# A change to a kernel

A Trainium2 kernel in raw Bass. Each change is traced through the code before it is run; then its result is given, and at the end why.

## The inputs

From the reference program:

~~~python
kernel_name = 'mk_adaln_ffn_d2_seqx_r2_0e5e32'
~~~

The reference program's inputs, by name, type and shape:

~~~text
x: float32 [32, 128, 1024]
itok_B_1_198: int32 [32]
itok_B_0_6: int32 [32]
L0_cond_weights: float32 [200, 128, 128]
L0_ffn_gate_w: float32 [64, 1024]
L0_ffn_wg: float32 [64, 1024, 384]
L0_ffn_wu: float32 [64, 1024, 384]
L0_ffn_wd: float32 [64, 384, 1024]
L1_cond_W: float32 [1024, 1024]
L1_cond_A: float32 [8, 16, 1024]
L1_cond_Bm: float32 [8, 1024, 16]
L1_cond_scalings: float32 [8]
L1_ffn_base_w: float32 [1024, 1024]
L1_ffn_base_b: float32 [1024]
L1_ffn_router_w: float32 [8, 1024]
L1_ffn_router_b: float32 [8]
L1_ffn_lora_A: float32 [8, 1024, 16]
L1_ffn_lora_B: float32 [8, 16, 1024]
~~~

## The kernel

This version passes the check below. Parts that the changes do not touch are left out, as marked.

~~~python
from contextlib import ExitStack
import concourse.bass as bass
from concourse import mybir
F32 = mybir.dt.float32
F32R = mybir.dt.float32r
BF16 = mybir.dt.bfloat16
I32 = mybir.dt.int32
ALU = mybir.AluOpType
ACT = mybir.ActivationFunctionType
AX_X = mybir.AxisListType.X
P = 128
NB = 32
D = 1024
E = 64
I = 384
CAP = 256
TOK = NB * P
NA = 8
R = 16
NX = D + NA + NA * R
CG = [(0, 392), (392, 784), (784, NX)]
MW = NX + 2 * R
XA = [784, NX + R]
ORD = [8, 0, 1, 2, 3, 4, 5, 6, 7]
UN = 1536
# ... lines 26 to 35 left out
        self.eng, self.sem, self.n = eng, sem, 0
# ... lines 37 to 42 left out
def adaln_ffn_kernel(nc, x, cond, adap, w0, gate_w, wg, wu, wd, W, A, Bm, scal,
                     base_w, base_b, router_w, router_b, lora_A, lora_B, out):
# ... lines 45 to 47 left out
    yd = nc.dram_tensor("yd", (TOK + P, D), F32, kind="Internal").ap()
    yd4 = yd.rearrange("t (f s) -> (t f) s", f=4)
    wdr = nc.dram_tensor("wdr", (TOK + P, E), F32, kind="Internal").ap()
    acc = nc.dram_tensor("accd", (TOK + P, D), F32, kind="Internal").ap()
    tab = nc.dram_tensor("tabd", (E * NB + 1, P), F32, kind="Internal").ap()
    tab_v = tab[0:E * NB, :].rearrange("(e i) t -> i e t", i=NB)
    atd = nc.dram_tensor("atd", (NA * P, 2 * P), F32, kind="Internal").ap()
    m8d = nc.dram_tensor("m8d", (3 * P, NX), F32, kind="Internal").ap()
    with ExitStack() as ctx:
        def sb(name, shape, dt, stack=None):
            return (stack or ctx).enter_context(nc.sbuf_tensor(name, shape, dt))
        def sem(name):
            return ctx.enter_context(nc.semaphore(name))
        ps = ctx.enter_context(nc.psum_tensor("ps", [P, 8, 512], F32))
        def bank(b, a=0, z=512, p=P):
            return ps[0:p, b, a:z]
# ... lines 64 to 78 left out
        laR = sb("laR", [P, 8, NA, R], F32)
        bmR = sb("bmR", [P, 8, NA, R], F32)
        moe = ExitStack()
        raw = sb("raw", [P, NRAW, UN], F32, moe)
        rt0 = ExitStack()
        wall = sb("wall", [P, 16, P], F32, rt0)
        yrow = sb("yrow", [P, NY, D], F32, rt0)
        rt0.close()
        hH = sb("hH", [P, 3, CAP], F32R, moe)
        hL = sb("hL", [P, 3, CAP], F32R, moe)
        ot = sb("ot", [P, 2, D], F32, moe)
        Wg = sb("Wg", [P, 2, 2, E], F32, moe)
        tokf = sb("tokf", [P, 4, 2], F32, moe)
        tq = sb("tq", [P, 4, 4, 2], F32, moe)
        idx4 = sb("idx4", [P, 4, 8], I32, moe)
        gu = sb("gu", [P, 2, CAP], F32, moe)
        sil = sb("sil", [P, CAP], F32, moe)
        prod = sb("prod", [P, CAP], F32, moe)
        G = sb("G", [P, 2, 2, P], F32, moe)
        Gj = sb("Gj", [P, 2, P], F32, moe)
        cnt = sb("cnt", [P, 2], F32, moe)
        yts = ExitStack()
        sb("ygap0", [P, 432], F32, yts)
        xkA = sb("xkA", [P, 1, D], F32, yts)
        sb("ygap1", [P, 80], F32, yts)
        yTH = sb("yTH", [P, 2, 8, 2 * P], F32R, yts)
        sb("ygap2", [P, 6 * UN - UN - 4096], F32, yts)
        xkB = sb("xkB", [P, 3, D], F32, yts)
        yTL = sb("yTL", [P, 2, 8, 2 * P], F32R, yts)
# ... lines 108 to 113 stand in the diff
        xt = sb("xt", [P, 4, D], F32, rt)
        gHL = sb("gHL", [P, 8, 2 * E], F32R, rt)
        lgt = sb("lgt", [P, 2, 2 * P], F32, rt)
        eye2 = sb("eye2", [P, E], F32, rt)
        gw = raw[0:E, 0, 0:D]
        gwp = raw[0:E, 1, 0:D]
        zrow = sb("zrow", [P, 256], F32, rt)
        macc = sb("macc", [P, NB + 1, E], BF16, rt)
        mask = sb("mask", [P, 4, E], BF16, rt)
        lgs = sb("lgs", [P, 4, E], F32, rt)
        top8 = sb("m8", [P, 4, 8], F32, rt)
        condi = sb("condi", [P, NB], I32, rt)
        adi = sb("adi", [P, NB], I32, rt)
        cidx = sb("cidx", [P, NB], I32, rt)
        pq = sb("pq", [P, 4], F32, rt)
        se = sb("se", [NB2, 2], F32, rt)
        srow = sb("srow", [NB2, CAP], F32, rt)
        c0s = sb("c0s", [NB2, P + 2], BF16, rt)
        oh1 = sb("oh1", [NB2, CAP], BF16, rt)
        oh = sb("oh", [NB2, CAP], BF16, rt)
        sb("rtgap", [P, 96], F32, rt)
        zz = sb("zz", [P, 4, E], F32, rt)
        zr = sb("zr", [P, 4, E], F32, rt)
        eb = sb("eb", [P, 4, E], F32, rt)
        wm = sb("wm", [P, 4, E], F32, rt)
        sm = sb("sm", [P, 4], F32, rt)
        rc = sb("rc", [P, 4], F32, rt)
        e32 = sb("e32", [P, 2, E], F32, rt)
        tacc = sb("tacc", [P, 2, 2 * E], F32, rt)
        tsum = sb("tsum", [P, 2, E], F32, rt)
        ct = sb("ct", [P, 4, P], F32, rt)
        cb = sb("cb", [P, 4, 2 * E], F32, rt)
        wy = sb("wy", [P, NB, E], F32, rt)
        rt.close()
        Xg = sb("Xg", [P, 2, 4, 256], F32, moe)
        XR = sb("XR", [P, 2, 4, 8, 32], F32, moe)
        XX = sb("XX", [P, 2, 8, 2 * CAP], F32R, moe)
        moe.close()
        x1 = sb("x1", [P, 6, D], F32)
        MH = sb("MH", [P, 8, MW], F32R)
# ... lines 154 to 159 stand in the diff
        BH = sb("BH", [P, 8, NX], F32R, pre)
        BL = sb("BL", [P, 8, NX], F32R, pre)
        pre.close()
        def xin(i):
            n = i // 4
            if i % 4 < NS or n == NB // 4 - 1:
                return xt[:, i % 4, :]
            return (xkB, xkC, xkA)[n // 3][:, n % 3, :]
        ar, lb, arp = x1[:, 4, :], x1[:, 5, :], x1[:, 1, :]
        def xq(t):
            return (bmR if t % 2 else laR)[:, :, :, :].rearrange("p q a r -> p (q a r)")
        def wr(k):
            return x1[:, 2 + k % 2, :].rearrange("p (q d) -> p q d", q=8)
        xT = sb("xT", [P, 8, 8, P], F32R)
        m8 = sb("m8a", [P, 2, NX], F32R)
        lbH = sb("lbH", [P, D], F32R)
        lbL = sb("lbL", [P, D], F32R)
        bias = sb("bias", [P, D], F32)
        rb = sb("rb", [P, NA], F32)
        xas = sb("xas", [P, P], F32)
        xaS = sb("xaS", [P, P], F32R)
        lg2 = sb("lg2", [P, NA], F32)
# ... lines 182 to 186 left out
        e2 = sb("e2", [P, 2, NA], F32)
        g2 = sb("g2", [P, NA], F32)
        sm2 = sb("sm2", [P, 2], F32)
        gate = sb("gate", [P, NA], F32)
# ... lines 191 to 193 left out
        osb = sb("osb", [P, 3, D], F32)
# ... lines 195 to 202 left out
        d_small, d_bc, d_gw, d_la = sem("d_small"), sem("d_bc"), sem("d_gw"), sem("d_la")
# ... lines 204 to 209 left out
        d_wy = sem("d_wy")
        s_c0, s_oh, s_g0, s_rc = sem("s_c0"), sem("s_oh"), sem("s_g0"), sem("s_rc")
        s_lgc = sem("s_lgc")
        d_w = [sem(f"d_w{i}") for i in range(8)]
        WG = [(b, b + 1) for b in range(4)] + [(b, b + 7) for b in range(4, NB, 7)]
        wgroup = {b: g for g, (lo, hi) in enumerate(WG) for b in range(lo, hi)}
        s_pc, s_cst, s_cidx, s_dv, s_zr = sem("s_pc"), sem("s_cst"), sem("s_cidx"), sem("s_dv"), sem("s_zr")
        s_gt, s_gh, s_gl = sem("s_gt"), sem("s_gh"), sem("s_gl")
        s_Y, s_yr, s_yq, s_T, s_yh, s_yl = sem("s_Y"), sem("s_yr"), sem("s_yq"), sem("s_T"), sem("s_yh"), sem("s_yl")
        s_lt, s_lte, s_lg = sem("s_lt"), sem("s_lte"), sem("s_lg")
        s_z, s_e, s_wy, s_mask, s_cum = sem("s_z"), sem("s_e"), sem("s_wy"), sem("s_mask"), sem("s_cum")
        s_cte, s_cb, s_idx = sem("s_cte"), sem("s_cb"), sem("s_idx")
        d_raw = [sem(f"d_raw{i}") for i in range(NRAW)]
        s_H, s_L, s_up, s_dn = sem("s_H"), sem("s_L"), sem("s_up"), sem("s_dn")
        s_tq, s_f, s_c2, s_gs = sem("s_tq"), sem("s_f"), sem("s_c2"), sem("s_gs")
        s_hh, s_hl = sem("s_hh"), sem("s_hl")
        s_x0, s_h0 = sem("s_x0"), sem("s_h0")
        s_sl, s_hp, s_out, s_tok, s_wc = sem("s_sl"), sem("s_hp"), sem("s_out"), sem("s_tok"), sem("s_wc")
        d_g = [sem(f"d_g{i}") for i in range(2)]
        d_xg = [sem(f"d_xg{i}") for i in range(2)]
# ... lines 230 to 236 stand in the diff
        d_ab, d_bi = sem("d_ab"), sem("d_bi")
        d_x1 = [sem(f"d_x1{i}") for i in range(6)]
        d_xq = [sem(f"d_xq{i}") for i in range(2)]
        s_xr, s_arp = sem("s_xr"), sem("s_arp")
        d_o = [sem(f"d_o{i}") for i in range(3)]
        s_at, s_ath, s_atl, s_lbh, s_lbl = sem("s_at"), sem("s_ath"), sem("s_atl"), sem("s_lbh"), sem("s_lbl")
        s_xh, s_xl = sem("s_xh"), sem("s_xl")
        s_xa, s_xat, s_xah, s_xal = sem("s_xa"), sem("s_xat"), sem("s_xah"), sem("s_xal")
        d_at, d_m8, s_xc, s_k8 = sem("d_at"), sem("d_m8"), sem("s_xc"), sem("s_k8")
        d_ga = [sem(f"d_ga{i}") for i in range(2)]
        d_gm = [sem(f"d_gm{i}") for i in range(2)]
        s_mz, s_xz = sem("s_mz"), sem("s_xz")
        s_mm, s_z2, s_e2, s_mg, s_mt, s_mth, s_mtl = [sem(n) for n in ("s_mm", "s_z2", "s_e2", "s_mg", "s_mt", "s_mth", "s_mtl")]
        s_lo, s_fin, s_pb, s_pad = sem("s_lo"), sem("s_fin"), sem("s_pb"), sem("s_pad")
        units, pos = [], {}
        def stream(kinds, e):
            for k in kinds:
                pos[(k, e)] = len(units)
                units.append((k, e))
        for e in range(E):
            stream(["gA", "uA", "gB", "uB", "dA", "dB"] if e else ["gA", "gB", "uA", "uB", "dA", "dB"], e)
        def unit_src(n):
            k, e = units[n]
            h = 0 if k[1] == "A" else 1
            if k[0] == "d":
                return wd[e].rearrange("(j p) h -> p j h", p=P)[:, :, h * 512:(h + 1) * 512]
            v = (wg if k[0] == "g" else wu)[e].rearrange("(p k) i -> p k i", k=8)
            return v[:, 4 * h:4 * h + 4, :]
        def unit_dst(n):
            j = 3 if units[n][0][0] == "d" else 4
            return raw[:, n % NRAW, :].rearrange("p (j c) -> p j c", j=j)
        def wait_retired(eng, n):
            k, e = units[n]
            if k[0] == "d":
# ... lines 271 to 277 stand in the diff
        @block.sync
        def _(eng):
            def load_t(i):
                eng.dma_start(xin(i), x_r[i * P:(i + 1) * P, :]).then_inc(d_x[i % 4], 16)
            eng.dma_start(condi[:, :], bcast(cond, NB)).then_inc(d_small, 16)
            load_t(0)
            eng.dma_start(gw, gate_w).then_inc(d_gw, 16)
            load_t(1)
            eng.dma_start(adi[:, :], bcast(adap, NB)).then_inc(d_bc, 16)
            load_t(2)
            for a in range(NA):
                eng.dma_start(scp[R * a:R * a + R, :],
                              scal[a:a + 1].rearrange("(a n) -> a n", a=1).to_broadcast([R, 1])).then_inc(d_bc, 16)
            def load_unit(n):
                if n >= NRAW:
                    eng.wait_ge(s_L, n - NRAW + 1)
                if n < NRAW:
                    k = units[n][0]
                    v = (wg if k[0] == "g" else wu)[0].rearrange("(f a h j) i -> j h a f i", f=4, a=32, h=2)
                    f0 = 0 if k[1] == "A" else 2
# ... lines 298 to 326 left out
            for n in range(len(units)):
# ... lines 328 to 332 left out
                    eng.wait_ge(d_xg[1], 16)
                load_unit(n)
                if n == 1:
                    for k in range(KEEP):
                        store_kept(k)
                if n == NRAW + 1:
                    for k in range(KEEP, NB // 4):
                        store_kept(k)
                if n >= 100 and n % 4 == 0 and n < 100 + 4 * NA:
                    e = (n - 100) // 4
                    with nc.allow_non_contiguous_dma(reason="64-byte rows"):
                        eng.dma_start(laR[:, :, e, :],
                                      lora_A[e].rearrange("(q p) r -> p q r", p=P)).then_inc(d_la, 16)
                        eng.dma_start(bmR[:, :, e, :],
                                      Bm[e].rearrange("(q p) r -> p q r", p=P)).then_inc(d_la, 16)
            def load_w(k):
                with nc.allow_non_contiguous_dma(reason="128-byte runs"):
                    for f in range(4):
                        c = f * 256 + 32 * k
# ... lines 352 to 373 stand in the diff
                eng.wait_ge(s_ml, 1)
                for h in range(3):
                    eng.dma_start(m8d[h * P:(h + 1) * P, :], (ML if h == 1 else MH)[:, 7, 0:NX].bitcast(F32))\
                       .then_inc(d_m8, 16)
            def store_at():
                eng.wait_ge(s_atl, 2)
                for h, T in enumerate((MH, ML)):
                    eng.dma_start(atd[:, h * P:(h + 1) * P].rearrange("(a p) c -> p a c", p=P),
                                  T[:, 6, 0:D].rearrange("p (a c) -> p a c", a=NA).bitcast(F32)).then_inc(d_at, 16)
            store_m8()
            for k in range(2, 8):
                eng.wait_ge(s_wl, k)
                load_w(k)
                if k == 4:
                    store_at()
            def load_x(t):
                eng.dma_start(x1[:, t % 6, :], acc[t * P:(t + 1) * P, :]).then_inc(d_x1[t % 6], 16)
            eng.wait_ge(d_sc, 32 * E)
            load_x(0)
            load_x(1)
            eng.wait_ge(s_wl, 8)
# ... lines 395 to 404 left out
            eng.wait_ge(s_wl, 9)
            load_x(3)
            eng.wait_ge(s_m, 9)
            eng.dma_start(bias[:, :], bcast(base_b, D)).then_inc(d_bi, 16)
            eng.dma_start(rb[:, :], bcast(router_b, NA)).then_inc(d_bi, 16)
# ... lines 410 to 413 left out
            for t in range(4, NB + 6):
# ... lines 415 to 417 left out
                if t < NB:
                    eng.dma_start(x1[:, t % 6, :], acc[t * P:(t + 1) * P, :]).then_inc(d_x1[t % 6], 16)
# ... lines 420 to 422 left out
            for n, g in enumerate((2, 0, 1)):
                a, z = CG[g][0], min(CG[g][1], D)
# ... lines 425 to 429 left out
        def _(eng):
# ... lines 431 to 434 left out
            eng.affine_select(out=ident[:, :], in_=ident[:, :], compare_op=ALU.not_equal, fill=1.0,
                              base=0, pattern=[[-1, P]], channel_multiplier=1)
            eng.affine_select(out=tri[:, :], in_=tri[:, :], compare_op=ALU.is_ge, fill=0.0,
                              base=0, pattern=[[1, P]], channel_multiplier=-1)
            eng.iota(pf[:, :], [[0, 1]], base=0, channel_multiplier=1, allow_small_or_imprecise_dtypes=True)
            eng.iota(slot[:, :], [[P, 2]], base=0, channel_multiplier=1, allow_small_or_imprecise_dtypes=True)
            eng.iota(dum[:, :], [[0, 1]], base=TOK, channel_multiplier=1, allow_small_or_imprecise_dtypes=True)
            eng.iota(e32[:, :, :], [[0, 2], [NB, E]], base=0, channel_multiplier=0,
# ... lines 443 to 451 left out
            eng.affine_select(out=comp[:, :], in_=comp[:, :], compare_op=ALU.is_ge, fill=0.0,
                              base=-1, pattern=[[-1, P]], channel_multiplier=1)
            eng.iota(srow[:, :], [[1, CAP]], base=0, channel_multiplier=0,
# ... lines 455 to 538 left out
            eng.wait_ge(s_m, 9)
# ... lines 540 to 546 left out
            for t in range(NB):
                eng.wait_ge(d_x1[t % 6], 16 * (t // 6 + 1))
                eng.tensor_tensor(x1[:, t % 6, :], x1[:, t % 6, :], bias[:, :], ALU.add).then_inc(s_pb, 1)
# ... lines 550 to 553 left out
        def _(eng):
# ... lines 555 to 664 left out
            def up(e):
                eng.wait_ge(s_vl, 2 * e + 2)
                for b in range(3):
                    n = 3 * e + b
                    if n >= 2:
                        eng.wait_ge(s_gs, n - 1)
# ... lines 671 to 676 left out
                            s, o = (u + 2) % NHL, (k % 4) * I + b * P
                            wh, wl, xx = HR[:, s, o:o + P], LR[:, s, o:o + P], XX[:, e % 2, k, :]
                            if k == 0:
                                eng.matmul(bank(out), wh, xx, start=True, stop=False)
                                eng.matmul(bank(out, 0, CAP), wl, xx[:, 0:CAP], start=False, stop=False)
                            else:
                                eng.matmul(bank(out, 0, CAP), wl, xx[:, 0:CAP], start=False, stop=False)
                                mm = eng.matmul(bank(out), wh, xx, start=False, stop=(k == 7))
                    mm.then_inc(s_up, 1)
            def down(e):
                eng.wait_ge(s_L, pos[("dB", e)] + 1)
                for j in range(3):
                    eng.wait_ge(s_hl, 3 * e + j + 1)
                    for o in range(4):
                        c, h = divmod(o, 2)
                        if j == 0 and e:
                            eng.wait_ge(s_out, 4 * (e - 1) + o + 1)
                        s = (pos[("dA" if h == 0 else "dB", e)] + 2) % NHL
                        for m, (X, Wt) in enumerate([(hH, HR), (hL, HR), (hH, LR)]):
                            mm = eng.matmul(bank(4 + o), X[:, j, c * P:(c + 1) * P], Wt[:, s, j * 512:(j + 1) * 512],
# ... lines 697 to 720 stand in the diff
            for e in range(E):
                up(e)
                down(e)
            turn_b(16)
            eng.wait_ge(s_bl, 18)
            for j in range(9):
                eng.wait_ge(s_wl, j + 1)
                if j >= 2:
                    eng.wait_ge(s_ml, j - 1)
                if j == 1:
                    eng.wait_ge(s_out, 4 * E)
                if j == 3:
                    eng.wait_ge(s_arp, 1)
                    for f in range(2):
                        for r in range(4):
                            q = 4 * f + r
                            mm = eng.transpose(bank(6 + f, r * P, (r + 1) * P), arp[:, q * P:(q + 1) * P], ident[:, :])
                        mm.then_inc(s_at, 1)
                b0 = 3 * (j % 2)
                for q in range(8):
                    for m, (X, Y) in enumerate([(WH, BH), (WH, BL), (WL, BH)]):
# ... lines 742 to 744 left out
                mm.then_inc(s_m, 1)
# ... lines 746 to 763 left out
            def lora(t, groups=(0, 1, 2)):
# ... lines 765 to 768 left out
                for m, (X, Y) in enumerate([(mgH, lbH), (mgH, lbL), (mgL, lbH)]):
                    for g in groups:
                        a, z = CG[g]
                        z = min(z, D)
# ... lines 773 to 832 left out
        def _(eng):
            def evac_y(i):
# ... lines 835 to 838 left out
                eng.activation(yrow[:, i % NY, 0:512].rearrange("q (f j a) -> q f a j", f=2, j=8),
                               bank(0).rearrange("q (f a j) -> q f a j", f=2, j=8), ACT.Copy).then_inc(s_yr, 1)
# ... lines 841 to 844 left out
            def high_y(i, f):
# ... lines 846 to 849 left out
                eng.activation(yTH[:, p % 2, 4 * f:4 * f + 4, c * P:(c + 1) * P],
                               bank(2 + f).rearrange("p (k t) -> p k t", k=4), ACT.Copy).then_inc(s_yh, 1)
            def evac_l(p):
# ... lines 853 to 855 left out
                eng.activation(lgt[:, p % 2, :], bank(4, 0, 2 * P), ACT.Copy).then_inc(s_lte, 1)
            def copy_l(p):
# ... lines 858 to 862 left out
                eng.activation(lgs[:, b:b + 2, :], bank(5, 0, 2 * E).rearrange("p (c e) -> p c e", c=2), ACT.Copy)\
# ... lines 864 to 867 left out
            def copy_c(q):
# ... lines 869 to 872 left out
                eng.activation(ct[:, q % 4, :], bank(6 + q % 2, 0, P), ACT.Copy)
                eng.activation(cb[:, q % 4, :], bank(6 + q % 2, P, 2 * P), ACT.Copy).then_inc(s_cte, 1)
# ... lines 875 to 878 left out
            def share(i):
                eng.wait_ge(s_rc, i + 1)
                eng.activation(wy[:, i, :], wm[:, i % 4, :], ACT.Copy, scale=rc[:, i % 4:i % 4 + 1]).then_inc(s_wy, 1)
# ... lines 882 to 887 left out
            eng.activation(gHL[:, :, 0:E], bank(4).rearrange("p (k e) -> p k e", k=8), ACT.Copy).then_inc(s_gh, 1)
# ... lines 889 to 911 left out
            def split(k, e):
# ... lines 913 to 920 left out
                eng.activation(HR[:, (n + 2) % NHL, :], raw[:, n % NRAW, :], ACT.Copy).then_inc(s_H, 1)
            def spread(e):
# ... lines 923 to 925 left out
                for q in range(4):
                    eng.activation(tq[0:32, e % 4, q, :], tokf[32 * q:32 * q + 32, e % 4, :], ACT.Copy)\
                       .then_inc(s_tq, 1)
                eng.wait_ge(s_tq, 4 * e)
                for f in range(1, 4):
                    eng.activation(tq[32 * f:32 * f + 32, e % 4, :, :], tq[0:32, e % 4, :, :], ACT.Copy)\
                       .then_inc(s_f, 1)
            def high_0(n):
                eng.wait_ge(s_x0, n + 1)
                c, g = divmod(n, 2)
                eng.activation(XX[:, 0, 4 * g:4 * g + 4, c * P:(c + 1) * P],
                               bank(4 + n).rearrange("p (j t) -> p j t", j=4), ACT.Copy).then_inc(s_h0, 1)
            def high_x(e, c):
# ... lines 939 to 943 left out
                if e >= 2:
                    eng.wait_ge(s_up, 3 * (e - 1))
                eng.activation(XX[:, e % 2, :, c * P:(c + 1) * P].rearrange("p j (q t) -> p q j t", q=4), XR[:, c, :, :, :],
                               ACT.Copy).then_inc(s_vh, 1)
            def copy_2(n):
                eng.wait_ge(s_up, n + 1)
                if n:
                    eng.wait_ge(s_hp, n)
                b0 = 2 * (n % 2)
                eng.activation(gu[:, :, :], ps[:, b0:b0 + 2, CAP:2 * CAP], ACT.Copy).then_inc(s_c2, 1)
            def silu(n):
                eng.wait_ge(s_gs, n + 1)
                eng.activation(sil[:, :], gu[:, 0, :], ACT.Silu).then_inc(s_sl, 1)
            def high_h(n):
                e, b = divmod(n, 3)
                eng.wait_ge(s_hp, n + 1)
                if e:
                    eng.wait_ge(s_dn, 4 * e)
                eng.activation(hH[:, b, :], prod[:, :], ACT.Copy).then_inc(s_hh, 1)
            def result(e, c, h):
                if e:
                    eng.wait_ge(d_sc, 32 * e)
                eng.wait_ge(s_wc, e + 1)
# ... lines 967 to 972 stand in the diff
                    eng.activation(BH[:, :, D:D + NA], bank(0, 0, 64).rearrange("p (q a) -> p q a", q=8), ACT.Copy)\
                       .then_inc(s_bh, 1)
                else:
                    j, f = divmod(n - 1, 2)
                    eng.activation(BH[:, 4 * f:4 * f + 4, j * P:(j + 1) * P],
                                   bank(n % 4).rearrange("p (q n) -> p q n", q=4), ACT.Copy).then_inc(s_bh, 1)
            split("gA", 0)
            split("gB", 0)
            spread(1)
            split("uA", 0)
            split("uB", 0)
            eng.activation(sil[:, 0:1], pf[:, 0:1], ACT.Silu)
            for n in range(4):
                high_0(n)
            split("dA", 0)
            split("dB", 0)
            copy_2(0)
            silu(0)
            high_h(0)
# ... lines 992 to 1003 left out
            high_h(2)
            for k in ("uA", "gB", "uB", "dA"):
                split(k, 1)
            for e in range(1, E):
                if e < E - 2:
                    spread(e + 2)
                for o in range(4):
                    result(e - 1, o // 2, o % 2)
                if e < E - 1:
                    high_x(e + 1, 0)
                    high_x(e + 1, 1)
                split("dB", e)
                copy_2(3 * e)
                silu(3 * e)
                high_h(3 * e)
                if e + 1 < E:
                    split("gA", e + 1)
                copy_2(3 * e + 1)
                silu(3 * e + 1)
# ... lines 1023 to 1055 stand in the diff
                b0 = 3 * (j % 2)
                if k == 8:
                    eng.activation(MH[:, 7, 0:784].rearrange("p (g n) -> p g n", g=2), ps[:, b0:b0 + 2, 0:392], ACT.Copy,
                                   scale=scp[:, 0:1])
                    eng.activation(MH[:, 7, 784:NX], bank(b0 + 2, 0, NX - 784), ACT.Copy, scale=scp[:, 0:1])\
                       .then_inc(s_mh, 1)
                    return
                if k == 6:
                    eng.wait_ge(d_at, 32)
                if k == 7:
                    eng.wait_ge(d_m8, 48)
                eng.activation(MH[:, k, 0:784].rearrange("p (g n) -> p g n", g=2), ps[:, b0:b0 + 2, 0:392], ACT.Copy)
                eng.activation(MH[:, k, 784 + R:NX + R], bank(b0 + 2, 0, NX - 784), ACT.Copy).then_inc(s_mh, 1)
            def high_t():
                for f in range(2):
                    eng.wait_ge(s_at, f + 1)
                    eng.activation(MH[:, 6, 0:D].rearrange("p (a k r) -> p k a r", a=NA, k=8)[:, 4 * f:4 * f + 4],
                                   bank(6 + f).rearrange("p (k a r) -> p k a r", k=4, a=NA), ACT.Copy).then_inc(s_ath, 1)
            def high_r(t):
                eng.wait_ge(s_xr, t + 1)
                if t >= 4:
                    eng.wait_ge(s_mm, t - 3)
                eng.activation(xth(t).rearrange("p j (q t) -> p q j t", q=4), xr(t), ACT.Copy).then_inc(s_xh, 1)
            def copy_a(t):
                eng.wait_ge(d_ga[t % 2], 16 * (t // 2 + 1))
                if t >= 2:
                    eng.wait_ge(s_mm, t - 1)
                c = XA[t % 2]
                for h, T in enumerate((MH, ML)):
                    mm = eng.activation(T[:, :, c:c + R],
                                        ats[:, t % 2, h * P:(h + 1) * P].rearrange("p (k r) -> p k r", k=8), ACT.Copy)
                mm.then_inc(s_xc, 1)
            def high_a(t):
                eng.wait_ge(s_xat, t + 1)
                if t:
                    eng.wait_ge(s_k8, t)
                eng.activation(xaS[:, :], bank(6, 0, P), ACT.Copy).then_inc(s_xah, 1)
            def exp2(t):
                eng.wait_ge(s_z2, t + 1)
                if t >= 2:
                    eng.wait_ge(s_mg, t - 1)
                eng.activation(e2[:, t % 2, :], z2[:, 0:NA], ACT.Exp).then_inc(s_e2, 1)
            def high_g(t):
                eng.wait_ge(s_mt, t + 1)
# ... lines 1100 to 1106 stand in the diff
                if j == 8:
                    copy_a(0)
                    high_r(0)
                high_m(j)
                if j + 2 < 9:
                    high_w(j + 2)
                if j == 2:
                    high_t()
            copy_a(1)
            eng.wait_ge(d_ab, 32)
            high_r(1)
            eng.activation(lbH[:, :], lb, ACT.Copy).then_inc(s_lbh, 1)
            for t in range(NB):
                if t:
                    high_a(t - 1)
                if t and t + 1 < NB:
                    copy_a(t + 1)
                if t:
                    exp2(t - 1)
                if t + 2 < NB:
# ... lines 1127 to 1133 left out
        def _(eng):
# ... lines 1135 to 1152 left out
            eng.tensor_tensor(gHL[:, :, E:2 * E], bank(4).rearrange("p (k e) -> p k e", k=8),
                              gHL[:, :, 0:E].bitcast(F32), ALU.subtract).then_inc(s_gl, 1)
# ... lines 1155 to 1165 left out
            def evac_q(i):
# ... lines 1167 to 1170 left out
                eng.tensor_copy(yrow[:, i % NY, 512:D].rearrange("q (f j a) -> q f a j", f=2, j=8),
                                bank(1).rearrange("q (f a j) -> q f a j", f=2, j=8)).then_inc(s_yq, 1)
            def low_y(i, f):
# ... lines 1174 to 1176 left out
                eng.tensor_tensor(yTL[a], bank(2 + f).rearrange("p (k t) -> p k t", k=4), yTH[a].bitcast(F32),
                                  ALU.subtract).then_inc(s_yl, 1)
# ... lines 1179 to 1182 left out
            def shift(i):
                eng.wait_ge(s_dv, seen["m", i])
                b = i % 4
                eng.tensor_scalar(zz[:, b, :], lgs[:, b, :], top8[:, b, 0:1], ZMIN, ALU.subtract, ALU.max)\
# ... lines 1187 to 1304 left out
            def split(k, e):
# ... lines 1306 to 1309 left out
                eng.tensor_tensor(LR[:, (n + 2) % NHL, :], raw[:, n % NRAW, :], HR[:, (n + 2) % NHL, :].bitcast(F32),
                                  ALU.subtract).then_inc(s_L, 1)
            def low_0(n):
# ... lines 1313 to 1315 left out
                mm = eng.tensor_tensor(XX[:, 0, 4 * g:4 * g + 4, lo:lo + P],
                                       bank(4 + n).rearrange("p (j t) -> p j t", j=4),
                                       XX[:, 0, 4 * g:4 * g + 4, hi:hi + P].bitcast(F32), ALU.subtract)
# ... lines 1319 to 1327 left out
            def low_x(e, c):
                eng.wait_ge(s_vh, 2 * (e - 1) + c + 1)
                lo, hi = CAP + c * P, c * P
                eng.tensor_tensor(XX[:, e % 2, :, lo:lo + P].rearrange("p j (q t) -> p q j t", q=4), XR[:, c, :, :, :],
                                  XX[:, e % 2, :, hi:hi + P].rearrange("p j (q t) -> p q j t", q=4).bitcast(F32),
                                  ALU.subtract).then_inc(s_vl, 1)
# ... lines 1334 to 1337 left out
            def join(n):
                b0 = 2 * (n % 2)
                eng.wait_ge(s_c2, n + 1)
                eng.tensor_tensor(gu[:, :, :], ps[:, b0:b0 + 2, 0:CAP], gu[:, :, :], ALU.add).then_inc(s_gs, 1)
# ... lines 1342 to 1346 left out
            def low_h(n):
                eng.wait_ge(s_hh, n + 1)
                eng.tensor_tensor(hL[:, n % 3, :], prod[:, :], hH[:, n % 3, :].bitcast(F32), ALU.subtract)\
# ... lines 1350 to 1387 left out
            low_h(0)
            split("dB", 0)
            join(1)
            turn_x(1, 0)
            product(1)
            turn_x(1, 1)
            low_h(1)
            count(2)
            token(2)
            join(2)
            low_x(1, 0)
            product(2)
            low_x(1, 1)
            low_h(2)
            column(0)
            column(1)
            index(2)
            for k in ("gA", "uA", "gB", "uB"):
                split(k, 1)
# ... lines 1407 to 1412 stand in the diff
                    turn_x(e + 1, 1)
                    if e + 2 < E:
                        index(e + 2)
                    low_x(e + 1, 0)
                    low_x(e + 1, 1)
                join(3 * e)
                if e < E - 1:
                    column(e + 1)
                product(3 * e)
                low_h(3 * e)
                split("dB", e)
                join(3 * e + 1)
                if e < E - 3:
                    count(e + 3)
                product(3 * e + 1)
                if e < E - 3:
                    token(e + 3)
# ... lines 1430 to 1445 stand in the diff
                    ins = eng.tensor_tensor(BL[:, :, D:D + NA], bank(0, 0, 64).rearrange("p (q a) -> p q a", q=8),
                                            BH[:, :, D:D + NA].bitcast(F32), ALU.subtract)
                else:
                    j, f = divmod(n - 1, 2)
                    a = (slice(None), slice(4 * f, 4 * f + 4), slice(j * P, (j + 1) * P))
# ... lines 1451 to 1462 stand in the diff
            def low_m(j):
                k = ORD[j]
                eng.wait_ge(s_mh, j + 1)
                b0 = 3 * (j % 2)
                if k == 8:
                    for g, (a, z) in enumerate(CG):
                        mm = eng.scalar_tensor_tensor(ML[:, 7, a:z], bank(b0 + g, 0, z - a), scp[:, 0:1],
                                                      MH[:, 7, a:z].bitcast(F32), ALU.mult, ALU.subtract)
                    mm.then_inc(s_ml, 1)
                    return
                eng.tensor_tensor(ML[:, k, 0:784].rearrange("p (g n) -> p g n", g=2), ps[:, b0:b0 + 2, 0:392],
                                  MH[:, k, 0:784].rearrange("p (g n) -> p g n", g=2).bitcast(F32), ALU.subtract)
                eng.tensor_tensor(ML[:, k, 784 + R:NX + R], bank(b0 + 2, 0, NX - 784),
                                  MH[:, k, 784 + R:NX + R].bitcast(F32), ALU.subtract).then_inc(s_ml, 1)
            def permute_a():
                eng.wait_ge(d_ab, 32)
                for f in range(4):
                    mm = eng.tensor_copy(arp.rearrange("p (j f i) -> p f j i", f=4, j=8)[:, f],
                                         ar.rearrange("p (f j i) -> p f j i", f=4, j=8)[:, f])
                mm.then_inc(s_arp, 1)
            def low_t():
                for f in range(2):
                    eng.wait_ge(s_ath, f + 1)
                    a = (slice(None), slice(4 * f, 4 * f + 4))
                    eng.tensor_tensor(ML[:, 6, 0:D].rearrange("p (a k r) -> p k a r", a=NA, k=8)[a],
                                      bank(6 + f).rearrange("p (k a r) -> p k a r", k=4, a=NA),
                                      MH[:, 6, 0:D].rearrange("p (a k r) -> p k a r", a=NA, k=8)[a].bitcast(F32),
                                      ALU.subtract).then_inc(s_atl, 1)
            def low_r(t):
                eng.wait_ge(s_xh, t + 1)
                if t >= 4:
                    eng.wait_ge(s_mm, t - 3)
                eng.tensor_tensor(xtl(t).rearrange("p j (q t) -> p q j t", q=4), xr(t),
# ... lines 1496 to 1502 stand in the diff
                    permute_a()
                if j == 8:
                    turn_r(0)
                    low_r(0)
                low_m(j)
                if j + 2 < 9:
                    low_w(j + 2)
                if j == 2:
                    low_t()
            eng.memset(z2[:, 8:14], 1e30).then_inc(s_pad, 1)
            def copy_3(t):
                eng.wait_ge(s_mm, t + 1)
                if t == 0:
                    eng.wait_ge(s_xz, 1)
                else:
                    eng.wait_ge(s_xat, t)
                b2, o = lbank(t) + 2, 0 if t % 2 == 0 else 392 - R
                eng.tensor_copy(xas[:, 0:3 * R].rearrange("p (h r) -> p h r", h=3),
                                bank(b2, o, o + R).unsqueeze(1).to_broadcast([P, 3, R])).then_inc(s_xa, 1)
            def low_a(t):
                eng.wait_ge(s_xah, t + 1)
                eng.tensor_tensor(xaS[2 * R:3 * R, :], ps[2 * R:3 * R, 6, 0:P], xaS[2 * R:3 * R, :].bitcast(F32),
                                  ALU.subtract).then_inc(s_xal, 1)
            def gate_of(t):
                b2, o = lbank(t) + 2, D - XA[0] + R * (1 - t % 2)
# ... lines 1528 to 1531 left out
                ch.link(eng.tensor_tensor(lg2[:, :], bank(b2, o, o + NA), rb[:, :], ALU.add))
# ... lines 1533 to 1535 left out
                ch.link(eng.tensor_scalar(z2[:, 0:NA], lg2[:, :], mx2[:, 0:1], ZMIN, ALU.subtract, ALU.max))
# ... lines 1537 to 1540 left out
                ch.link(eng.scalar_tensor_tensor(g2[:, :], zr2[:, 0:NA], 0.5, e2[:, t % 2, :], ALU.is_ge, ALU.mult,
# ... lines 1542 to 1546 left out
                eng.tensor_tensor(mg[:, :].rearrange("p (a r) -> p a r", a=NA),
                                  bank(b2, o + NA, o + NA + P).rearrange("p (a r) -> p a r", a=NA),
                                  gate[:, :].unsqueeze(2).to_broadcast([P, NA, R]), ALU.mult).then_inc(s_mg, 1)
            def low_g(t):
                eng.wait_ge(s_mth, t + 1)
                eng.tensor_tensor(mgL[:, :], bank(7, 0, P), mgH[:, :].bitcast(F32), ALU.subtract)\
                   .then_inc(s_mtl, 1)
            def final(t):
# ... lines 1555 to 1559 left out
                eng.tensor_tensor(osb[:, t % 3, 0:784].rearrange("p (g n) -> p g n", g=2), ps[:, b0:b0 + 2, 0:392],
                                  x1[:, s, 0:784].rearrange("p (g n) -> p g n", g=2), ALU.add).then_inc(s_fin, 1)
                eng.tensor_tensor(osb[:, t % 3, 784:D], bank(b0 + 2, o, o + D - 784), x1[:, s, 784:D],
                                  ALU.add).then_inc(s_fin, 1)
            def final_last():
# ... lines 1565 to 1568 left out
                for n, g in enumerate((2, 0, 1)):
                    a, z = CG[g]
                    z = min(z, D)
                    i = o if g == 2 else 0
                    eng.wait_ge(s_lo, t + 1 + n)
                    eng.tensor_tensor(osb[:, t % 3, a:z], bank(b0 + g, i, i + z - a), x1[:, s, a:z], ALU.add)\
# ... lines 1575 to 1578 left out
            eng.tensor_tensor(lbL[:, :], lb, lbH[:, :].bitcast(F32), ALU.subtract).then_inc(s_lbl, 1)
# ... lines 1580 to 1620 left out
~~~

## The check

Each version is built for the chip and then run in the instruction-level simulator with its race detector on. The run must end, and the outputs must be finite and agree with the reference within bounds. A version can fail by a data race, a semaphore race, a deadlock, NaN or inf, wrong values, a read of memory that it has not written, or a refusal by the build. The simulator fills memory that was never written with NaN and refuses most reads of bytes that still belong to an earlier tile.

## Change 1, to the kernel above

~~~diff
--- before.py
+++ after.py
@@ -108,6 +108,10 @@
         sb("ygap3", [P, 6 * UN - 4096], F32, yts)
         xkC = sb("xkC", [P, 3, D], F32, yts)
         yts.close()
+        xbs = ExitStack()
+        sb("xbgap", [P, 2 * UN], F32, xbs)
+        xbA = sb("xbA", [P, 3, D], F32, xbs)
+        xbs.close()
         HR = sb("HR", [P, NHL, UN], F32R, moe)
         LR = sb("LR", [P, NHL, UN], F32R, moe)
         rt = ExitStack()
@@ -154,6 +158,7 @@
         ML = sb("ML", [P, 8, MW], F32R)
         ats = sb("ats", [P, 2, 2 * P], F32)
         xr0 = sb("xr0", [P, 4, 8, 32], F32)
+        sb("wgap", [P, 464], F32)
         pre = ExitStack()
         WL = sb("WL", [P, 2, 8, P], F32R, pre)
         WH = sb("WH", [P, 2, 8, P], F32R, pre)
@@ -230,7 +235,7 @@
         d_wg = [sem(f"d_wg{i}") for i in range(2)]
         s_vt, s_vh, s_vl, s_i4, s_gwp = sem("s_vt"), sem("s_vh"), sem("s_vl"), sem("s_i4"), sem("s_gwp")
         d_sc = sem("d_sc")
-        d_bw = [sem(f"d_bw{i}") for i in range(5)]
+        d_bw = [sem(f"d_bw{i}") for i in range(4)]
         d_wr = [sem(f"d_wr{i}") for i in range(2)]
         s_bf, s_bh, s_bl, s_wh, s_wl = sem("s_bf"), sem("s_bh"), sem("s_bl"), sem("s_wh"), sem("s_wl")
         s_m, s_mh, s_ml = sem("s_m"), sem("s_mh"), sem("s_ml")
@@ -271,7 +276,11 @@
                 eng.wait_ge(s_dn, 4 * (e + 1))
             else:
                 eng.wait_ge(s_up, 3 * (e + 1))
-        SB = [0, 1, 4, 5]
+        XB = [0, 1, 4, 5, 3]
+        def base(j):
+            return xbA[:, j, :] if j < 3 else x1[:, XB[j - 3], :]
+        def base_group(j):
+            return 0 if j < 3 else 1 if j < 5 else 2
         def bcast(ap1, n):
             return ap1.rearrange("(a n) -> a n", a=1).to_broadcast([P, n])
         block = ctx.enter_context(nc.Block())
@@ -352,22 +361,21 @@
                         eng.dma_start(wr(k)[:, :, 32 * f:32 * f + 32],
                                       W.rearrange("(q p) d -> p q d", p=P)[:, :, c:c + 32]).then_inc(d_wr[k % 2], 16)
             def load_b(j):
-                if j >= 4:
-                    eng.wait_ge(s_bf, 2 * j - 5)
-                eng.dma_start(x1[:, SB[j % 4], :], base_w[j * P:(j + 1) * P, :]).then_inc(d_bw[j % 4], 16)
+                eng.dma_start(base(j), base_w[j * P:(j + 1) * P, :]).then_inc(d_bw[base_group(j)], 16)
+            eng.wait_ge(s_dn, 4 * (E - 1))
+            for j in range(3):
+                load_b(j)
             eng.wait_ge(s_L, len(units) - 2)
-            eng.dma_start(x1[0:NA, 2, :], router_w).then_inc(d_bw[4], 16)
-            load_b(0)
-            load_b(1)
+            eng.dma_start(x1[0:NA, 2, :], router_w).then_inc(d_bw[3], 16)
+            load_b(3)
+            load_b(4)
             eng.wait_ge(s_L, len(units))
-            load_b(2)
-            load_b(3)
-            load_w(1)
+            for j in range(5, 8):
+                load_b(j)
             eng.wait_ge(s_bf, 1)
             load_w(0)
-            for j in range(4, 8):
-                load_b(j)
             eng.wait_ge(s_bf, 17)
+            load_w(1)
             eng.dma_start(ar, A.rearrange("a r d -> (a r) d")).then_inc(d_ab, 16)
             eng.dma_start(lb, lora_B.rearrange("e r d -> (e r) d")).then_inc(d_ab, 16)
             def store_m8():
@@ -697,24 +705,26 @@
                                             start=(j == 0 and m == 0), stop=(j == 2 and m == 2))
                         if j == 2:
                             mm.then_inc(s_dn, 1)
-                        if e == E - 1 and j >= 1:
-                            turn_b(8 * (j - 1) + 2 * o)
-                            turn_b(8 * (j - 1) + 2 * o + 1)
+                        if e == E - 1:
+                            for n in ([o], [4 + 2 * o, 5 + 2 * o], [12 + o])[j]:
+                                turn_b(n)
             def turn_b(n):
+                if n == 2:
+                    eng.wait_ge(s_gs, 3 * E)
                 if n == 0:
-                    eng.wait_ge(d_bw[4], 16)
-                    eng.wait_ge(s_gs, 3 * E)
+                    eng.wait_ge(d_bw[3], 16)
+                    eng.wait_ge(s_gs, 3 * E - 1)
                     for q in range(8):
                         mm = eng.transpose(bank(0, q * NA, (q + 1) * NA), x1[0:NA, 2, q * P:(q + 1) * P],
                                            ident[0:NA, 0:NA])
                 else:
                     j, f = divmod(n - 1, 2)
-                    eng.wait_ge(d_bw[j % 4], 16 * (j // 4 + 1))
+                    eng.wait_ge(d_bw[base_group(j)], 16 * (3, 2, 3)[base_group(j)])
                     if n >= 4:
                         eng.wait_ge(s_bl, n - 2)
                     for r in range(4):
                         q = 4 * f + r
-                        mm = eng.transpose(bank(n % 4, r * P, (r + 1) * P), x1[:, SB[j % 4], q * P:(q + 1) * P],
+                        mm = eng.transpose(bank(n % 4, r * P, (r + 1) * P), base(j)[:, q * P:(q + 1) * P],
                                            ident[:, :])
                 mm.then_inc(s_bf, 1)
             turn_0()
@@ -967,6 +977,16 @@
                 eng.wait_ge(s_dn, 4 * e + 2 * c + h + 1)
                 eng.activation(ot[:, c, h * 512:(h + 1) * 512], bank(4 + 2 * c + h), ACT.Copy,
                                scale=wcol[:, c * E + e:c * E + e + 1]).then_inc(s_out, 1)
+            def high_w(j):
+                k = ORD[j]
+                if k < 8:
+                    eng.wait_ge(d_wr[k % 2], 64 * (k // 2 + 1))
+                    src = wr(k)
+                else:
+                    src = bmR[:, :, :, :].rearrange("p q a r -> p q (a r)")
+                if j >= 2:
+                    eng.wait_ge(s_m, j - 1)
+                eng.activation(WH[:, j % 2, :, :], src, ACT.Copy).then_inc(s_wh, 1)
             def high_b(n):
                 eng.wait_ge(s_bf, n + 1)
                 if n == 0:
@@ -1023,33 +1043,26 @@
                 high_h(3 * e + 1)
                 if e + 1 < E:
                     split("uA", e + 1)
+                else:
+                    eng.wait_ge(s_dn, 4 * (E - 1))
+                    eng.wait_ge(d_la, 16 * 16)
+                    high_w(0)
                 copy_2(3 * e + 2)
+                if e == E - 1:
+                    eng.activation(BH[:, :, D + NA:NX], laR[:, :, :, :].rearrange("p q a r -> p q (a r)"), ACT.Copy)\
+                       .then_inc(s_bh, 1)
                 silu(3 * e + 2)
                 high_h(3 * e + 2)
                 if e + 1 < E:
                     for k in ("gB", "uB", "dA"):
                         split(k, e + 1)
-            eng.wait_ge(d_la, 16 * 16)
-            eng.activation(BH[:, :, D + NA:NX], laR[:, :, :, :].rearrange("p q a r -> p q (a r)"), ACT.Copy)\
-               .then_inc(s_bh, 1)
-            for n in range(8):
+            for n in range(12):
                 high_b(n)
             for o in range(4):
                 result(E - 1, o // 2, o % 2)
-                high_b(8 + 2 * o)
-                high_b(9 + 2 * o)
+                high_b(12 + o)
             high_b(16)
             eng.wait_ge(s_dn, 4 * E)
-            def high_w(j):
-                k = ORD[j]
-                if k < 8:
-                    eng.wait_ge(d_wr[k % 2], 64 * (k // 2 + 1))
-                    src = wr(k)
-                else:
-                    src = bmR[:, :, :, :].rearrange("p q a r -> p q (a r)")
-                if j >= 2:
-                    eng.wait_ge(s_m, j - 1)
-                eng.activation(WH[:, j % 2, :, :], src, ACT.Copy).then_inc(s_wh, 1)
             def high_m(j):
                 k = ORD[j]
                 eng.wait_ge(s_m, j + 1)
@@ -1100,7 +1113,6 @@
                 if t:
                     eng.wait_ge(s_lo, t)
                 eng.activation(mgH[:, :], bank(7, 0, P), ACT.Copy).then_inc(s_mth, 1)
-            high_w(0)
             high_w(1)
             eng.wait_ge(d_sc, 32 * E)
             for j in range(9):
@@ -1407,6 +1419,12 @@
             count(3)
             token(3)
             split("dA", 1)
+            def low_w(j):
+                k = ORD[j]
+                eng.wait_ge(s_wh, j + 1)
+                src = wr(k) if k < 8 else bmR[:, :, :, :].rearrange("p q a r -> p q (a r)")
+                eng.tensor_tensor(WL[:, j % 2, :, :], src, WH[:, j % 2, :, :].bitcast(F32), ALU.subtract)\
+                   .then_inc(s_wl, 1)
             for e in range(1, E):
                 if e < E - 1:
                     turn_x(e + 1, 0)
@@ -1430,16 +1448,19 @@
                 low_h(3 * e + 1)
                 if e + 1 < E:
                     split("gA", e + 1)
+                else:
+                    low_w(0)
                 join(3 * e + 2)
+                if e == E - 1:
+                    eng.wait_ge(s_up, 3 * E)
+                    eng.wait_ge(s_bh, 1)
+                    eng.tensor_tensor(BL[:, :, D + NA:NX], laR[:, :, :, :].rearrange("p q a r -> p q (a r)"),
+                                      BH[:, :, D + NA:NX].bitcast(F32), ALU.subtract).then_inc(s_bl, 1)
                 product(3 * e + 2)
                 low_h(3 * e + 2)
                 if e + 1 < E:
                     for k in ("uA", "gB", "uB", "dA"):
                         split(k, e + 1)
-            eng.wait_ge(s_up, 3 * E)
-            eng.wait_ge(s_bh, 1)
-            eng.tensor_tensor(BL[:, :, D + NA:NX], laR[:, :, :, :].rearrange("p q a r -> p q (a r)"),
-                              BH[:, :, D + NA:NX].bitcast(F32), ALU.subtract).then_inc(s_bl, 1)
             for n in range(17):
                 eng.wait_ge(s_bh, n + 2)
                 if n == 0:
@@ -1451,12 +1472,6 @@
                     ins = eng.tensor_tensor(BL[a], bank(n % 4).rearrange("p (q n) -> p q n", q=4),
                                             BH[a].bitcast(F32), ALU.subtract)
                 ins.then_inc(s_bl, 1)
-            def low_w(j):
-                k = ORD[j]
-                eng.wait_ge(s_wh, j + 1)
-                src = wr(k) if k < 8 else bmR[:, :, :, :].rearrange("p q a r -> p q (a r)")
-                eng.tensor_tensor(WL[:, j % 2, :, :], src, WH[:, j % 2, :, :].bitcast(F32), ALU.subtract)\
-                   .then_inc(s_wl, 1)
             def turn_r(t):
                 eng.wait_ge(d_xq[t % 2], 64 * (t // 2 + 1))
                 eng.transpose(xr(t).rearrange("p q j t -> p (q j t)"), xq(t)).then_inc(s_xr, 1)
@@ -1496,7 +1511,6 @@
                                   xth(t).rearrange("p j (q t) -> p q j t", q=4).bitcast(F32),
                                   ALU.subtract).then_inc(s_xl, 1)
             eng.wait_ge(s_dn, 4 * E)
-            low_w(0)
             low_w(1)
             for j in range(9):
                 if j == 1:
~~~

### Trace

1. The diff, in order.
 - Adds overlay `xbA` ([P,3,D]) behind `xbgap` (2*UN), over HR.
 - Adds `wgap` (464 floats) before WL/WH/BH/BL.
 - `d_bw` goes from 5 to 4 semaphores.
 - `SB` becomes `XB`, `base`, `base_group`.
 - Sync: base loads are regrouped, `load_w(1)` moves behind `s_bf` 17, and a `s_dn` wait is new.
 - PE: `turn_b` is spread over j = 0, 1, 2 of the last `down`, with banks 0 to 3 and new `s_gs` waits.
 - ScalarE: `high_w(0)` and the laR copy into BH move into e = 63; `high_b` is reordered.
 - VectorE: `low_w(0)` and the laR subtract into BL move into e = 63.

2. Addresses, in floats from the start of `raw`. NRAW is not printed, but `load_unit` treats every n < NRAW as g or u, and the first four units are gA, gB, uA, uB. The two-step `s_L` waits (len-2, then len) for x1 (6144 = 4*UN) also fit NRAW = 4. `yTL` sits at 8*UN and units start at slot 2, which fits NHL = 8. Buffers hH through cnt add up to 5706 floats, 5712 when padded to 32 bytes. So HR starts at 6144+5712 = 11856 and LR at 24144. LR slots 1, 2, 3, 4 start at 25680, 27216, 28752, 30288. LR ends at 36432, Xg at 38480, XR at 40528, XX at 48720.

3. Which slots are live at the end? Unit n uses (n+2)%8. Units 376 and 377 (dA, dB of e=62) use slots 2 and 3; 378 to 381 use 4 to 7; 382 and 383 use 0 and 1. `xbA` spans 2*UN to 4*UN of HR, exactly slots 2 and 3. Sync waits `s_dn` >= 4*(E-1) = 252, reached by the last matmul of `down(62)`. No later unit is split into these slots. That load is ordered.

4. New positions: x1 to 6144, MH to 15680, ML to 25216, ats to 25728, xr0 to 26752, wgap to 27216. WL is 27216..29264 and WH is 29264..31312. Does `low_w(0)` or `high_w(0)` hit live LR? WL[0] is 27216..28240 in slot 2; WH[0] is 29264..30288, ending exactly with slot 3. Both slots are retired at `s_dn` 252. ScalarE waits for that and for `d_la` 256 (16 DMAs of 16) before `high_w(0)`; `low_w(0)` waits `s_wh` 1. `down(63)` reads LR slots 0 and 1, ending at 27216, where WL begins. WH[1] touches slot 4, but `high_w(1)` still follows the wait `s_dn` 4*E. Closed.

5. BH is 31312..40592, BL 40592..49872. The laR copy writes columns 1032..1160 of each row: row 0 at 32344 in LR slot 5, row 7 ending at 40592, into XR and the first 64 floats of XX[0]. It stands after `copy_2(191)`, which waits `s_up` >= 192, so `up(63)` has finished with LR 4 to 7 and XX. XR's last readers, `high_x(63)` and `low_x(63)`, precede `up(63)` through `s_vl` 128. BL's write waits `s_up` 192 and `s_bh` 1, the laR increment. Full BH blocks come later still and do not reach LR 0 and 1.

6. Space: BL's end rises by 1856 bytes to 49872 floats. Adding laR and bmR gives 51920 floats, 207680 bytes, against about 208 KiB. That leaves about 5,100 bytes for the constants of the omitted lines. Their total cannot be formed; printed users suggest ident 512 bytes, wcol about 512, and tri, slot, pf, scp and others small. Nothing printed shows an overflow.

7. Base rows in x1. j = 3..7 go to x1 slots 0, 1, 4, 5, 3; the router goes to slot 2. At `s_L` 382 units 380 and 381 (raw 0 and 1, floats 0..3072) are split; x1 slots 0, 1, 2 are just those. Slots 3, 4, 5 wait for `s_L` 384. `load_w(0)` overwrites slot 2 after `s_bf` 1, the router transpose. `load_w(1)` overwrites slot 3, `ar` slot 4 and `lb` slot 5, after `s_bf` 17, when every base transpose is complete. `arp` in slot 1 follows `d_ab`, also later.

8. Semaphore counts: groups receive 3, 2 and 3 DMAs, hence 48, 32, 48; `turn_b` waits 16*(3,2,3). The router uses `d_bw[3]` at 16. Each wait takes the full sum, so the Trainium skill's warning in "DMA: Bandwidth & Descriptors" about early completions filling a shared count does not bite.

9. PSUM. `up` number n uses banks 2*(n%2) and the next: 190 uses 0 and 1, 191 uses 2 and 3. `turn_b(0)` waits `s_gs` 191, so `join(190)` and its `copy_2` are done with banks 0 and 1; `turn_b(1)` follows it. `turn_b(2)` waits `s_gs` 192, freeing banks 2 and 3 for n=2 and n=3. From n=4, bank n%4 needs the subtract of n-4. laR makes `s_bl` 1, so that subtract makes it n-2, the awaited value, and the subtract itself followed the ScalarE read through `s_bh`. Results use banks 4 to 7.

10. Can PE, ScalarE and VectorE lock?
 - j=0 issues turns 0..3; turn 2 needs `join(191)`, which needs only `up(63)` and ScalarE's `copy_2(191)`.
 - j=1 issues 4..11; turn 4 needs `s_bl` 2, from subtract 0 after `low_h(191)`, which rests on `product(2)` work and not on down's j=1. Turn 11 needs `s_bl` 9, subtract 7.
 - ScalarE runs `high_b(0..11)` before any last result; turn 11 comes before j=2, so this ends.
 - j=2: o=0 raises `s_dn`, then turn 12 needs `s_bl` 10 (subtract 8). `result` o then `high_b(12+o)` matches the PE order. Turn 16 needs `s_bl` 14, subtract 12.
 - ScalarE's `s_dn` 252 wait repeats what `result(62)` already awaited. Sync's earlier wait rests on `down(62)`, whose weights sync has already issued.

 No cycle.

11. Moved W work: `s_wh` and `s_wl` still rise in j order. `high_w(1)` (k=0) needs `d_wr[0]` 64 from `load_w(0)`; `high_w(2)` (k=1) needs `load_w(1)`, issued at `s_bf` 17 without need of any `s_wl`. `low_w(0)` reads bmR, ordered by `s_wh`. The functions are defined before their first calls. MH and ML cover `xbA`'s bytes, but their first writes need `s_m`, after `turn_b(16)`.

12. Nothing found fails. The riskiest new access is `low_w(0)`/`high_w(0)` writing over LR during `down(63)`. It is closed by `eng.wait_ge(s_dn, 4 * (E - 1))` together with the 464-float gap that places WL exactly at slot 2. The remaining doubt is space and the omitted lines. The forecast is a pass.

Verdict before the run: it passes the check (chance of passing: 87 in 100).

### Result

The version passed the check.

## Why change 1 passed

A near version failed with a data race:

~~~text
RaceCondition: Single-core race (core 0)
WRITE(xT) without proper synchronization with prior op READ(WH) which is PE instruction #9861, but this WRITE is only synchronized with PE instructions through #9822.
Prior Instruction I-16293 :  PE Matmult out=[dt.float32@ps_set+1024:[[4096, 128], [1, 376]]] in=[dt.float32r@BH_set+5424:[[9280, 128], [1, 376]], dt.float32r@WH_set+512:[[2048, 128], [1, 128]]] start_tensor_calc=False stop_tensor_calc=False tile_size=(128, 128) tile_position=(0, 0) 
[cut]
~~~

From that version to this one:

~~~diff
--- before.py
+++ after.py
@@ -159,6 +159,6 @@
         ats = sb("ats", [P, 2, 2 * P], F32)
         xr0 = sb("xr0", [P, 4, 8, 32], F32)
+        sb("wgap", [P, 464], F32)
         pre = ExitStack()
-        sb("wgap", [P, 464], F32, pre)
         WL = sb("WL", [P, 2, 8, P], F32R, pre)
         WH = sb("WH", [P, 2, 8, P], F32R, pre)
~~~

The easiest place to break is outside the new overlay. `pre.close()` returns the W and B buffers' bytes, and `xT` then starts where the stack stands.

In floats from `raw`, `xr0` ends at 26752 and the gap puts `WL` at 27216 and `WH` at 29264. With `sb("wgap", [P, 464], F32)` in `ctx`, `xT` also starts at 27216. Its first four 1024-float slots then coincide with `WL[0]`, `WL[1]`, `WH[0]` and `WH[1]`, the same relative placement as before the change.

At j == 8, `high_r(0)` and `low_r(0)` come before `high_m(8)` and `low_m(8)`. Their engines have therefore waited only for `s_m` 8, while PE's j = 8 matmuls read W half 0. The t = 0 slots must lie in half 1. `xth` and `xtl` are left out, so slots 1 and 3 are an inference.

The near version frees the gap with `pre`, so `xT` starts at 26752 and slot 3 spans 29824 to 30848. That cuts into `WH[0]` from q = 4. The message names a read at `WH_set+512`, which is half 0, q = 4. PE #9861 is 39 past #9822, which fits the third matmul of q = 4 in j = 8. The write is likely `high_r(0)` or `low_r(0)`.

The deciding rule, that a write over live bytes must follow their last read, comes from the message. The addresses come from the code.

On a chip. No chip run of this version is shown, and a pass in the simulator leaves that open.

The trace in hindsight. The forecast was right. Steps 4 and 5 decided it: they place WL at 27216 and order the early W and laR writes after `s_dn` 252 and `s_up` 192. The trace never placed `xT` after `pre.close()`, so it missed the gap's effect on what follows it.

Step 10 is false where it says subtract 0 "rests on `product(2)` work": at e = 63 the code runs `product(3 * e + 2)`, which is `product(191)`.

Step 2's NRAW and NHL, and the space total of step 6, rested on left-out lines. Step 11's claim about the first MH and ML writes saw only the printed ones. The pass settles the space doubt and shows no race or deadlock in the simulated run.

To carry over. When a gap moves overlaid buffers whose bytes are reused after the overlay closes, check that the later tensor moves by the same amount, comparing slot by slot with reads still in flight.
